# A change to a kernel

A Trainium2 kernel in raw Bass. Each change is traced through the code before it is run; then its result is given, and at the end why.

## The inputs

From the reference program:

~~~python
kernel_name = 'mk_seq_preln_d1_jaxref_r8_2e1bd5'
_drawn_inputs = setup_inputs
def setup_inputs(seed: int=0):
    np.random.seed(seed)
    _w = jnp.asarray
    def _L0_attn_setup():
        import math
        import jax, jax.numpy as jnp
        import numpy as np
        H = 16
        EPS = 1e-06
        def _rmsnorm(x, w):
            xf = x.astype(jnp.float32)
            y = xf * jax.lax.rsqrt(jnp.mean(xf * xf, axis=-1, keepdims=True) + EPS)
            return (y * w).astype(x.dtype)
        key = jax.random.key(seed)
        ks = jax.random.split(key, 4)
        B, S, D = (4, 192, 256)
        return {'x': jax.random.normal(ks[0], (B, S, D), jnp.float32), 'w_qkv': jax.random.normal(ks[1], (D, 3 * D), jnp.float32) * (1.0 / math.sqrt(D)), 'b_qkv': jnp.zeros((3 * D,), jnp.float32), 'q_ln_w': jnp.ones((D,), jnp.float32), 'k_ln_w': jnp.ones((D,), jnp.float32), 'w_out': jax.random.normal(ks[2], (D, D), jnp.float32) * (1.0 / math.sqrt(D)), 'b_out': jnp.zeros((D,), jnp.float32)}
    _L0_attn_in = _L0_attn_setup()
    def _L0_ffn_setup():
        import jax, jax.numpy as jnp
        import numpy as np
        HIDDEN = 256
        INTER = 688
        LUT_SIZE = 16
        def _ghost_linear(x, idx, lut):
            w = lut[idx]
            return jnp.einsum('bsh,oh->bso', x, w)
        key = jax.random.key(seed)
        k_x, k_lut, k_g, k_u, k_d = jax.random.split(key, 5)
        x = jax.random.normal(k_x, (2, 512, HIDDEN), dtype=jnp.float32)
        lut = jax.random.normal(k_lut, (LUT_SIZE,), dtype=jnp.float32) * 0.02
        gate_idx = jax.random.randint(k_g, (INTER, HIDDEN), 0, LUT_SIZE, dtype=jnp.int32)
        up_idx = jax.random.randint(k_u, (INTER, HIDDEN), 0, LUT_SIZE, dtype=jnp.int32)
        down_idx = jax.random.randint(k_d, (HIDDEN, INTER), 0, LUT_SIZE, dtype=jnp.int32)
        return {'x': x, 'lut': lut, 'gate_idx': gate_idx, 'up_idx': up_idx, 'down_idx': down_idx}
    _L0_ffn_in = _L0_ffn_setup()
    _d = {'L0_attn_x': _L0_attn_in['x'], 'L0_attn_w_qkv': _L0_attn_in['w_qkv'], 'L0_attn_b_qkv': _L0_attn_in['b_qkv'], 'L0_attn_q_ln_w': _L0_attn_in['q_ln_w'], 'L0_attn_k_ln_w': _L0_attn_in['k_ln_w'], 'L0_attn_w_out': _L0_attn_in['w_out'], 'L0_attn_b_out': _L0_attn_in['b_out'], 'L0_ffn_lut': _L0_ffn_in['lut'], 'L0_ffn_gate_idx': _L0_ffn_in['gate_idx'], 'L0_ffn_up_idx': _L0_ffn_in['up_idx'], 'L0_ffn_down_idx': _L0_ffn_in['down_idx']}
    _x0 = _d['L0_attn_x']
    _d['L0_attn_x'] = jax.random.normal(jax.random.fold_in(jax.random.key(seed), 1), (4, 1024, 256), dtype=_x0.dtype)
    del _x0
    return _d
def setup_inputs(seed=0):
    import zlib
    import numpy as np
    out = dict(_drawn_inputs(seed))
    spreads = {'L0_attn_b_qkv': (0.0, 0.1),
     'L0_attn_q_ln_w': (1.0, 0.6),
     'L0_attn_k_ln_w': (1.0, 0.587),
     'L0_attn_b_out': (0.0, 0.1)}
    factors = {}
    for name, (base, spread) in spreads.items():
        noise = np.random.default_rng([zlib.crc32(name.encode()), seed]).standard_normal(out[name].shape)
        drawn = base * np.exp(spread * noise) if base else spread * noise
        out[name] = jnp.asarray(drawn.astype(out[name].dtype))
    for name, factor in factors.items():
        out[name] = (out[name] * factor).astype(out[name].dtype)
    return out
~~~

## The kernel

This version passes the check below. Parts that the changes do not touch are left out, as marked.

~~~python
import struct
from contextlib import ExitStack
import concourse.bass as bass
from concourse import mybir
F32 = mybir.dt.float32
F32R = mybir.dt.float32r
BF16 = mybir.dt.bfloat16
I32 = mybir.dt.int32
ALU = mybir.AluOpType
ACT = mybir.ActivationFunctionType
AX_X = mybir.AxisListType.X
P = 128
BANK = 512
# ... lines 14 to 16 left out
class Tally:
    def __init__(self, eng):
        self.eng, self.seen = eng, {}
    def __call__(self, sem, by=1):
        name = sem.name
        self.seen[name] = (sem, self.seen.get(name, (sem, 0))[1] + by)
        return self.seen[name][1]
    def count(self, sem):
        return self.seen.get(sem.name, (sem, 0))[1]
    def settle(self):
        self.eng.drain()
        for sem, n in self.seen.values():
            self.eng.sem_inc(sem, -n)
        self.seen = {}
def layer_kernel(nc, x, w_qkv, b_qkv, q_ln_w, k_ln_w, w_out, b_out, lut, gate_idx, up_idx, down_idx, out):
    B, S, D = x.shape
    H = 16
    HD = D // H
    INTER = gate_idx.shape[0]
    NLUT = lut.shape[0]
    KD = D // P
    RT = S // P
    GH = 4
    NG = H // GH
    QC = 256
    NQC = S // QC
# ... lines 43 to 45 left out
    KROWS = NTERM * HD
    SROWS = KROWS + 3
    OC = (INTER + P - 1) // P
    OCP = OC * P
    LAST = INTER - (OC - 1) * P
    WCOLS = 2 * KD * OCP + OC * D
    UP0, DOWN0 = KD * OCP, 2 * KD * OCP
    NCH = WCOLS // BANK
    LUTB = NCH // (B - 1)
# ... lines 55 to 60 stand in the diff
    CHUNK_END = {UNITS.index((qc, 2 * qc + 1)): qc for qc in range(NQC)}
    def is_diag(l):
        qc, kt = UNITS[l]
        return kt >= 2 * qc
# ... lines 65 to 79 left out
    FILL_LEAD = 6
# ... lines 81 to 98 left out
    def place_jobs(carry, nxt):
        jobs = {u: [] for u in range(NG * NU)}
        if carry:
            for u, job in zip([0, 2, 5, 6], TAIL, strict=True):
                jobs[u].append(job + ("before",))
        for g in range(NG):
            for l, qc in CHUNK_END.items():
                u = NU * g + l + (4 if qc == NQC - 2 else 3)
                if u < NG * NU:
                    jobs[u].append(("C", g, qc))
            if g < NG - 1 or nxt:
                jobs[NU * g + CUT_UNIT + 1].append(("N", (g + 1) % NG))
        if nxt:
            free = [u for u in range(STATS_UNITS[-1] + 2, 3 * NU - FILL_LEAD - 7) if not jobs[u]]
            for u, step in zip(free, STEPS, strict=False):
                jobs[u] += step
            assert len(free) >= len(STEPS)
        for t, u in zip(range(EARLY_V, RT), [1, 3, 6, 8, 14, 15], strict=True):
            jobs[u].append(("V", t))
        g0 = (NG - 1) * NU
        for u, job in [(5, ("OT", 0)), (6, ("OP", 0)), (7, ("OP", 1)), (9, ("OT", 1)), (10, ("OP", 2)),
                       (11, ("OP", 3)), (16, ("OT", 2)), (17, ("OP", 4)), (18, ("OP", 5))]:
            jobs[g0 + u].append(job)
# ... lines 122 to 134 stand in the diff
                  for carry, nxt in ((False, True), (True, True), (True, False))}
    with ExitStack() as ctx:
        def sb(name, shape, dt=F32):
            return ctx.enter_context(nc.sbuf_tensor(name, shape, dt))
        def sem(name):
            return ctx.enter_context(nc.semaphore(name))
        ident = sb("ident", [P, P])
        identb = sb("identb", [P, P], BF16)
        causal = sb("causal", [P, BANK], BF16)
        wqkv = sb("wqkv", [P, KD, 3 * D])
        wout = sb("wout", [P, KD, D])
# ... lines 146 to 151 left out
        xnT = sb("xnT", [P, KD, S])
        stats = sb("stats", [P, RT, 6])
# ... lines 154 to 170 left out
        attn = sb("attn", [P, RT, D])
# ... lines 172 to 175 left out
        wlook = sb("wlook", [P, WCOLS])
# ... lines 177 to 188 left out
        whi = sb("whi", [P, WCOLS], F32R)
        wlo = sb("wlo", [P, WCOLS], F32R)
        xTh = sb("xTh", [P, 2, KD, CH], F32R)
        xTl = sb("xTl", [P, 2, KD, CH], F32R)
# ... lines 193 to 195 left out
        x2_dram = nc.dram_tensor("x2_scratch", (B * S, D), F32, kind="Internal").ap()
        sc = ctx.enter_context(nc.psum_tensor("sc", [P, 2, GH, QC], F32))
        mx = ctx.enter_context(nc.psum_tensor("mx", [P, 2, BANK], F32))
        ov = ctx.enter_context(nc.psum_tensor("ov", [P, BANK], F32))
        ms = ctx.enter_context(nc.psum_tensor("ms", [P, BANK], F32))
# ... lines 201 to 203 left out
        class Banks:
            def __init__(self):
                self.turn, self.turns = 0, None
            def of(self, *use):
                if self.turns is None:
                    k = self.turn % len(PROLOGUE)
                    self.turn += 1
                    return k, PROLOGUE[k]
                k = self.turns[use]
                return k, RING[k]
# ... lines 214 to 218 left out
        xin_used = sem("xin_used")
        xn_ready, xn_free = sem("xn_ready"), sem("xn_free")
        bank_free = [sem(f"bank_free{i}") for i in range(4)]
        misc_act, misc_dve = sem("misc_act"), sem("misc_dve")
        var_ready, rstd_ready = sem("var_ready"), sem("rstd_ready")
# ... lines 224 to 235 left out
        x2_ready = sem("x2_ready")
        x2_stored = [sem("x2_stored0"), sem("x2_stored1")]
        picked_ready, picked_free, lut_done = sem("picked_ready"), sem("picked_free"), sem("lut_done")
        dve_self, pool_self = sem("dve_self"), sem("pool_self")
        f_x2_in = [sem("f_x2_in0"), sem("f_x2_in1")]
        f_x2_used = sem("f_x2_used")
        f_w_ready, f_w_hi = sem("f_w_ready"), sem("f_w_hi")
        stacks_read = sem("stacks_read")
        f_xn_ready = sem("f_xn_ready")
        f_tr_ready, f_xhi_ready, f_xT_ready = sem("f_tr_ready"), sem("f_xhi_ready"), sem("f_xT_ready")
        f_gu_ready, f_silu_ready, f_gu_free, f_h_ready = sem("f_gu_ready"), sem("f_silu_ready"), sem("f_gu_free"), sem("f_h_ready")
        f_y_ready, f_y_free, f_out_ready = sem("f_y_ready"), sem("f_y_free"), sem("f_out_ready")
        f_stored = [sem("f_stored0"), sem("f_stored1")]
        x_rows = x.rearrange("b (t p) d -> b p t d", p=P)
        x_flat = x.rearrange("b s d -> (b s) d")
        out_flat = out.rearrange("b s d -> (b s) d")
        x2f = xin[:, :, :].rearrange("p (c t) d -> p c t d", c=2)
# ... lines 253 to 259 stand in the diff
        idx_gub = probs[:, :, :, :].rearrange("p a h q -> p (a h q)").bitcast(BF16)[:, 0:2 * OC * D].rearrange("p (g c d) -> p g c d", g=2, c=OC)
        idx_downb = attn[:, :, :].rearrange("p t d -> p (t d)").bitcast(BF16)[:, 0:KD * INTER].rearrange("p (h n) -> p h n", h=KD)
        IDX_BANKS = []
        for i in range(2):
            for k in range(KD):
                IDX_BANKS.append((P, (i * KD + k) * OCP, INTER,
                                  [idx_gub[0:min(P, INTER - c * P), i, c, k * P:(k + 1) * P] for c in range(OC)]))
        for c0, c1 in ((0, 4), (4, OC - 1), (OC - 1, OC)):
            rows = min(P, INTER - c0 * P)
            IDX_BANKS.append((rows, DOWN0 + c0 * D, (c1 - c0) * D,
                              [idx_downb[:, h, c * P:c * P + rows] for c in range(c0, c1) for h in range(KD)]))
        bias_row = attn[0:3, 0:4, :].rearrange("p a d -> p (a d)")
        bias_rest = attn[0:3, 4:8, :].rearrange("p a d -> p (a d)")
        bias_cut = parts[0:3, :, 0, :]
        GB = [scf[:, 0:BANK], scf[:, BANK:2 * BANK]]
        UB = [scf[:, 2 * BANK:3 * BANK], scf[:, 3 * BANK:4 * BANK]]
        YB = [mx[:, 0, :], mx[:, 1, :]]
        TB = [ov[:, :], ms[:, :]]
        block = ctx.enter_context(nc.Block())
        @block.sync
        def _(sp):
            n = Tally(sp)
            sp.dma_start(bias_row[:, 0:3 * D], b_qkv.partition_broadcast(3)).then_inc(bias_in, 16)
            sp.dma_start(bias_row[:, 3 * D:], b_out.partition_broadcast(3)).then_inc(bias_in, 16)
            sp.dma_start(xin[:, :, :], x_rows[0]).then_inc(x_in, 16)
            sp.dma_start(wqkv[:, :, :], w_qkv.rearrange("(k p) n -> p k n", p=P)).then_inc(weights_in, 16)
            sp.wait_ge(bias_cut_ready, 1)
            for i in range(3):
                sp.dma_start(bias[i:i + 1, :], bias_cut[i:i + 1, i, :]).then_inc(bias_placed, 16)
            sp.dma_start(lnw[:, 0:D], q_ln_w.partition_broadcast(P)).then_inc(consts_in, 16)
            sp.dma_start(lnw[:, D:], k_ln_w.partition_broadcast(P)).then_inc(consts_in, 16)
            sp.dma_start(wout[:, :, :], w_out.rearrange("(k p) n -> p k n", p=P)).then_inc(weights_in, 16)
            sp.dma_start(lut_sb[:, :], lut.partition_broadcast(P)).then_inc(consts_in, 16)
            def parts_out(quarters):
                for i in quarters:
                    sp.wait_ge(parts_ready, n(parts_ready))
                    cols = slice(i * S // 4, (i + 1) * S // 4)
                    sp.dma_start(parts_dram[:, :, :, cols].rearrange("i a p s -> p i a s"),
                                 parts[:, :, :, cols]).then_inc(parts_stored, 16)
                if 3 in quarters:
                    sp.wait_ge(parts_stored, n(parts_stored, 4 * 16))
            def stack(g):
                p0 = (g % 2) * (GH * HD)
                for dst, half, terms in ((qs[g], g // 2, Q_PART), (ks[g], 2 + g // 2, K_PART)):
                    for j, part in enumerate(terms):
                        sp.dma_start(dst[HD * j:HD * (j + 1), :, :],
                                     parts_dram[part, half, p0:p0 + GH * HD, :].rearrange("(h d) s -> d h s", h=GH)
                                     ).then_inc(stack_ready[g], 16)
            def shift(g):
                sp.wait_ge(mcutT_ready, n(mcutT_ready))
                for i in range(3):
                    sp.dma_start(qs[g][KROWS + i:KROWS + i + 1, :, :].rearrange("p h (t n) -> p (h t) n", n=P),
                                 mcutT[32 * i:32 * (i + 1), :]).then_inc(shift_ready, 16)
            def x2_out(r0, t):
                sp.wait_ge(x2_ready, n(x2_ready))
                sp.dma_start(x2_dram[bass.ds(r0 + t * P, P), :], x2t[:, t % 2, :]).then_inc(x2_stored[t % 2], 16)
            sp.sem_inc(stack_free, 1)
            parts_out(range(4))
            for g in range(NG - 1):
                stack(g)
            shift(0)
            def body(b, carry, nxt):
# ... lines 322 to 327 stand in the diff
                    for t in (RT - 2, RT - 1):
                        x2_out((b - 1) * S, t)
                shift(1)
# ... lines 331 to 333 left out
                if nxt:
                    sp.wait_ge(stack_free, n(stack_free))
# ... lines 336 to 338 left out
                if nxt:
                    sp.wait_ge(stack_free, n(stack_free))
                    stack(1)
                    sp.wait_ge(stack_free, n(stack_free))
                    stack(2)
                else:
                    sp.wait_ge(stack_free, n(stack_free, NG - 1))
                r0 = b * S
                for t in range(2):
                    sp.dma_start(xres[:, t, :], x_flat[bass.ds(r0 + t * P, P), :]).then_inc(xres_in[t], 16)
                for t in range(RT - 2 if nxt else RT):
# ... lines 350 to 352 left out
                    if t + 2 < RT:
                        sp.dma_start(xres[:, t % 2, :],
                                     x_flat[bass.ds(r0 + (t + 2) * P, P), :]).then_inc(xres_in[t % 2], 16)
                n.settle()
            n.settle()
            body(0, False, True)
# ... lines 359 to 369 stand in the diff
                    for t in range(TC):
                        sp.wait_ge(f_out_ready, n(f_out_ready))
                        sp.dma_start(out_flat[bass.ds(r0 + t * P, P), :], yt[:, t % 2, :]).then_inc(f_stored[t % 2], 16)
                    if more:
                        sp.wait_ge(f_x2_used, n(f_x2_used))
                        sp.dma_start(x2f[:, c], x2_dram[bass.ds(r0 + 2 * CH, CH), :].rearrange("(t p) d -> p t d", p=P)
                                     ).then_inc(f_x2_in[c], 16)
                n.settle()
            with sp.Fori(0, NCHUNK // 2 - 1) as i:
# ... lines 379 to 381 left out
        def _(pool):
            n = Tally(pool)
            nc.gpsimd.memset(ident[:, :], 0.0).then_inc(pool_self, 1)
# ... lines 385 to 395 left out
            pool.drain().then_inc(made, 1)
            def last_part(t):
                pool.wait_ge(p2_ready, n(p2_ready))
                r = rest[:, t % 2, :].rearrange("p (a r) -> p a r", a=4)
                cols = slice(t * P, (t + 1) * P)
                nc.gpsimd.tensor_tensor(parts[:, 2, :, cols], r, parts[:, 1, :, cols],
                                        ALU.subtract).then_inc(rest_free, 1)
                if t % 2 == 1:
                    pool.drain().then_inc(parts_ready, 1)
            def roots_of_rows(m):
                pool.wait_ge(var_ready, n(var_ready))
                nc.gpsimd.tensor_tensor(rstd[:, 0:m], var[:, 0:m], minus_half[:, 0:m], ALU.pow).then_inc(rstd_ready, 1)
# ... lines 408 to 413 left out
            pool.sem_inc(pool_self, -3)
# ... lines 415 to 426 left out
            n.settle()
            def body(b, carry, nxt):
                jobs = place_jobs(carry, nxt)
                step = 0
                for u in range(NG * NU):
# ... lines 432 to 437 left out
                    for job in jobs.get(u - 2, []):
                        if job[0] == "T":
                            last_part(job[1])
                    for job in jobs.get(u - 1, []):
                        if job[0] == "K":
# ... lines 443 to 448 stand in the diff
                        w = wlook[:, bass.ds((b * LUTB + i) * BANK, BANK)]
                        nc.gpsimd.tensor_tensor(w, w, picked[:, step % 2, :], ALU.add).then_inc(picked_free, 1)
                        step += 1
                n.settle()
# ... lines 453 to 462 stand in the diff
                n.settle()
            roots_of_rows(TC)
        @block.scalar
        def _(act):
            n = Tally(act)
            def x_part(t):
                act.wait_ge(misc_act, n(misc_act))
                k, m = banks.of("X", t)
                nc.scalar.copy(xnT[:, :, t * P:(t + 1) * P],
                               m[:, 0:D].rearrange("p (k r) -> p k r", k=KD)).then_inc(bank_free[k], 1)
            def v_part(t):
                act.wait_ge(misc_act, n(misc_act))
                k, m = banks.of("V", t)
                nc.scalar.copy(vaug[:, t, :, 0:HD],
                               m[:, 0:D].rearrange("p (h c) -> p h c", h=H)).then_inc(bank_free[k], 1)
            def qk_part(i, t):
                act.wait_ge(misc_act, n(misc_act))
                k, m = banks.of("QK"[i], t)
                nc.scalar.copy(qkraw[:, t % 2, i * D:(i + 1) * D], m[:, 0:D])
                last = nc.scalar.activation(sqj[:, i, :], m[:, 0:D], ACT.Square, accum_out=ss[:, t % 2, i:i + 1])
                if i == 0:
                    last.then_inc(bank_free[k], 1)
                else:
                    last.then_inc(ss_ready, 1)
                    act.drain().then_inc(bank_free[k], 1)
            def t_part(t):
                act.wait_ge(misc_act, n(misc_act))
# ... lines 490 to 496 left out
            banks = Banks()
            full = (OC - 1) * P
            for i, src in enumerate((gate_idx, up_idx)):
                act.dma_start(idx_gu[:, i, 0:OC - 1, :], src[0:full, :].rearrange("(c p) d -> p c d", p=P)).then_inc(idx_in, 16)
                act.dma_start(idx_gu[0:LAST, i, OC - 1, :], src[full:, :]).then_inc(idx_in, 16)
# ... lines 502 to 516 left out
            for i in range(2):
                nc.scalar.copy(idx_gub[:, i, 0:OC - 1, :], idx_gu[:, i, 0:OC - 1, :])
                nc.scalar.copy(idx_gub[0:LAST, i, OC - 1, :], idx_gu[0:LAST, i, OC - 1, :])
            nc.scalar.copy(idx_downb[:, :, :], idx_down[:, :, :]).then_inc(idx_cast, 1)
            for seq, (rows, c0, cols, _) in enumerate(IDX_BANKS):
                act.wait_ge(idx_bank, seq + 1)
                nc.scalar.copy(idxT[0:rows, c0:c0 + cols],
                               PROLOGUE[seq % 4].bitcast(BF16)[0:rows, 0:cols]).then_inc(idx_bank_free, 1)
            act.wait_ge(vaug_made, 1)
            banks.turns = START_TURNS
# ... lines 527 to 532 stand in the diff
                def out_chunk(u):
                    act.wait_ge(av_done, u + 1)
                    c = u // NU * NQC + CHUNK_END[u % NU]
                    nc.scalar.copy(oT[:, c % 2, :], ov[:, 0:QC]).then_inc(oT_ready, 1)
                def job_part(job):
                    kind = job[0]
                    if kind == "V":
                        v_part(job[1])
                    elif kind == "X":
                        x_part(job[1])
                    elif kind in "QK":
# ... lines 544 to 549 stand in the diff
                        nc.scalar.copy(attnT[:, :, :, :].rearrange("p t k r -> p (t k r)"), m).then_inc(bank_free[k], 1)
                for u in range(NG * NU):
                    l = u % NU
                    if u >= 2:
# ... lines 554 to 562 left out
                    for job in jobs.get(u - 2, []):
                        if job[0] == "T":
                            second_part(job[1])
                    for job in jobs.get(u - 1, []):
                        job_part(job)
                for job in jobs[NG * NU - 1]:
                    job_part(job)
                out_chunk(NG * NU - 1)
                for job in [] if nxt else TAIL:
                    job_part(job)
                n.settle()
# ... lines 574 to 597 stand in the diff
            ffn_pair(False)
        @block.vector
        def _(dve):
            n = Tally(dve)
# ... lines 602 to 604 left out
            def signal(s):
                nc.vector.engine_nop().then_inc(s, 1)
            banks = Banks()
            nc.vector.memset(ones3[:, :], 1.0)
            nc.vector.memset(mfull[:, :], LEAST)
            for c in [k * OCP for k in range(2 * KD)]:
                nc.vector.memset(idxT[:, c + INTER:c + OCP], -1.0)
            nc.vector.memset(idxT[:, DOWN0 + (OC - 1) * D:], -1.0)
# ... lines 613 to 619 left out
            nc.vector.tensor_tensor(bias_cut[:, 2, :], bias_rest[:, :], bias_cut[:, 1, :],
                                    ALU.subtract).then_inc(bias_cut_ready, 1)
            def rows_var(m):
                own()
                for t in range(m):
                    nc.vector.bn_aggr(mv[:, t, :], stats[:, t, :])
                own()
                nc.vector.tensor_scalar(var[:, 0:m], mv[:, 0:m, 1], 1e-5, None, ALU.add).then_inc(var_ready, 1)
            def normed(to, row, t):
                return nc.vector.tensor_scalar(to, row, mv[:, t, 0:1], rstd[:, t:t + 1], ALU.subtract, ALU.mult)
# ... lines 630 to 636 left out
            def norm_tile(t):
                if t == 0:
                    dve.wait_ge(rstd_ready, n(rstd_ready))
                dve.wait_ge(xn_free, n(xn_free))
                normed(xn[:, t % 2, :], xin[:, t, :], t).then_inc(xn_ready, 1)
                if t == RT - 1:
                    signal(xin_used)
            def qk_norm(t):
                dve.wait_ge(rs_ready, n(rs_ready))
                for i in range(2):
                    last = nc.vector.scalar_tensor_tensor(
                        out=qkn[:, i * D:(i + 1) * D], in0=qkraw[:, t % 2, i * D:(i + 1) * D],
                        scalar=rs[:, t % 2, i:i + 1], in1=lnw[:, i * D:(i + 1) * D], op0=ALU.mult, op1=ALU.mult)
                last.then_inc(qkn_ready, 1)
            def t_part(t):
# ... lines 652 to 654 left out
                nc.vector.tensor_tensor(rest[:, t % 2, :].rearrange("p (a r) -> p a r", a=4),
                                        m.rearrange("p (a r) -> p a r", a=4),
                                        parts[:, 0, :, t * P:(t + 1) * P], ALU.subtract).then_inc(bank_free[k], 1)
                signal(r1_ready)
            def fill_part(group, f):
# ... lines 660 to 662 left out
                for qt, k0, w, col, diag in pieces:
                    src = m[:, col:col + w]
                    at = slice(h * RT + qt, h * RT + qt + 1)
                    if diag:
                        last = nc.vector.tensor_tensor_reduce(
                            out=maxj[:, k, col:col + w], in0=src, in1=causal[:, BANK - w:], scale=1.0, scalar=LEAST,
                            op0=ALU.add, op1=ALU.max, accum_out=mdiag[:, at])
                    else:
                        last = nc.vector.reduce_max(mfull[:, at], src, AX_X)
                last.then_inc(bank_free[k], 1)
            def cut_maxima():
# ... lines 674 to 684 left out
                nc.vector.tensor_tensor(mcut[:, 2, :], mrest[:, 1, :], mcut[:, 1, :],
                                        ALU.subtract).then_inc(mcut_ready, 1)
            def n_part(group):
                dve.wait_ge(misc_dve, n(misc_dve))
                k, m = banks.of("N", group)
                nc.vector.tensor_copy(mcutT[0:96, :], m[0:96, 0:P // 2].bitcast(BF16)).then_inc(bank_free[k], 1)
                signal(mcutT_ready)
            dve.sem_inc(xn_free, 2)
            dve.sem_inc(rest_free, 2)
# ... lines 694 to 701 left out
            for step in STEPS:
                for kind, t in step:
# ... lines 704 to 707 left out
                    if kind == "R":
                        qk_norm(t)
                    elif kind == "T":
                        t_part(t)
                    else:
                        banks.of(kind, t)
            n.settle()
            banks.turns = START_TURNS
# ... lines 716 to 718 left out
            n_part(0)
            for f in EARLY:
                fill_part(1, f)
            dve.sem_inc(picked_free, 2)
# ... lines 723 to 728 stand in the diff
                step = 0
                def job_part(job):
                    kind = job[0]
                    if kind == "T":
# ... lines 733 to 738 stand in the diff
                        g, qc = job[1:3]
                        dve.wait_ge(misc_dve, n(misc_dve))
                        k, m = banks.of(*job)
                        o = m[:, 0:2 * P].rearrange("p (t h c) -> p t h c", t=2, h=GH)
                        nc.vector.reciprocal(rden[:, qc % 2, :, :], o[:, :, :, HD])
                        own()
                        nc.vector.tensor_tensor(
                            attn[:, 2 * qc:2 * qc + 2, g * GH * HD:(g + 1) * GH * HD].rearrange("p t (h c) -> p t h c", h=GH),
                            o[:, :, :, 0:HD], rden[:, qc % 2, :, :].unsqueeze(3).broadcast_to([P, 2, GH, HD]),
                            ALU.mult).then_inc(bank_free[k], 1)
                    elif kind == "OP":
                        t = job[1]
                        dve.wait_ge(x2_stored[t % 2], n(x2_stored[t % 2], 16))
                        dve.wait_ge(xres_in[t % 2], n(xres_in[t % 2], 16))
                        dve.wait_ge(misc_dve, n(misc_dve))
                        k, m = banks.of(*job)
                        nc.vector.tensor_tensor(x2t[:, t % 2, :], m[:, 0:D], xres[:, t % 2, :],
                                                ALU.add).then_inc(bank_free[k], 1)
                        signal(x2_ready)
                for u in range(NG * NU):
# ... lines 759 to 768 left out
                    for job in [job for v in range(NG * NU) if max(v - 2, soon) == u for job in jobs[v]]:
                        if job[0] == "X":
                            norm_tile(job[1])
                    if nxt and l in LUT_UNITS:
                        i, j = step % LUTB, step // LUTB
                        dve.wait_ge(picked_free, n(picked_free))
                        nc.vector.tensor_scalar(picked[:, step % 2, :], idxT[:, bass.ds((b * LUTB + i) * BANK, BANK)],
# ... lines 776 to 778 left out
                for job in jobs[NG * NU - 1] + ([] if nxt else TAIL):
                    job_part(job)
                n.settle()
            body(0, False, True)
# ... lines 783 to 827 stand in the diff
                                                ALU.mult).then_inc(f_gu_free, 1)
# ... lines 829 to 836 stand in the diff
                        nc.vector.tensor_tensor(yt[:, t % 2, :], YB[t % 2][:, 0:D], x2f[:, c, t, :],
                                                ALU.add).then_inc(f_y_free, 1)
                        signal(f_out_ready)
                    if more:
                        signal(f_x2_used)
                n.settle()
# ... lines 843 to 845 left out
            for i in range(2):
                dve.wait_ge(f_stored[i], n(f_stored[i], 16))
        @block.tensor
        def _(pe):
            n = Tally(pe)
            banks, reads = Banks(), {}
            def take(*use):
                k, m = banks.of(*use)
                pe.wait_ge(bank_free[k], n(bank_free[k]))
                reads[use] = k, n.count(bank_free[k]) + 1
                return m
            def evacuated(*use):
                k, count = reads[use]
                pe.wait_ge(bank_free[k], count)
            def transpose_rows(t):
                m = take("X", t)
                pe.wait_ge(xn_ready, n(xn_ready))
                for h in range(KD):
                    last = nc.tensor.transpose(m[:, h * P:(h + 1) * P], xn[:, t % 2, h * P:(h + 1) * P], ident[:, :])
                last.then_inc(misc_act, 1)
            def project(kind, t):
# ... lines 867 to 869 left out
                for h in range(KD):
                    last = nc.tensor.matmul(m[:, 0:D], xnT[:, h, t * P:(t + 1) * P], wqkv[:, h, c0:c0 + D],
                                            start=False, stop=h == KD - 1)
                    if kind == "Q" and h == 0:
                        last.then_inc(xn_free, 1)
                last.then_inc(misc_act, 1)
# ... lines 876 to 878 left out
            def transpose_qk(t):
                m = take("T", t)
                pe.wait_ge(qkn_ready, n(qkn_ready))
                for a in range(4):
                    last = nc.tensor.transpose(m[:, a * P:(a + 1) * P], qkn[:, a * P:(a + 1) * P], ident[:, :])
                last.then_inc(misc_act, 1)
            def fill(group, f):
# ... lines 886 to 888 left out
                for qt, k0, w, col, _ in pieces:
                    last = nc.tensor.matmul(m[:, col:col + w], qs[g][0:KROWS, h, qt * P:(qt + 1) * P],
                                            ks[g][0:KROWS, h, k0:k0 + w], start=True, stop=True)
                last.then_inc(fill_ready, 1)
# ... lines 893 to 897 left out
            def scores(g, l, u):
# ... lines 899 to 903 left out
                for h in range(GH):
                    last = nc.tensor.matmul(sc[:, u % 2, h, 0:w], ks[g][0:SROWS, h, kt * P:(kt + 1) * P],
                                            qs[g][0:SROWS, h, q0:q0 + w], start=True, stop=True)
                last.then_inc(sc_ready, 1)
            for k in range(4):
                pe.sem_inc(bank_free[k], 1)
# ... lines 910 to 926 left out
            pe.sem_inc(idx_read, 1)
            for seq, (rows, _, _, blocks) in enumerate(IDX_BANKS):
# ... lines 929 to 931 left out
                for block in blocks:
                    last = nc.tensor.transpose(m[0:rows, col:col + block.shape[0]], block,
                                               identb[0:block.shape[0], 0:block.shape[0]])
                    col += block.shape[0]
                last.then_inc(idx_bank, 1)
            pe.wait_ge(idx_bank_free, len(IDX_BANKS))
            pe.wait_ge(stack_ready[0], n(stack_ready[0], 2 * NTERM * 16))
            banks.turns = START_TURNS
# ... lines 940 to 945 left out
            for f in EARLY:
                fill(1, f)
                if f == 2:
                    scores(0, 0, 0)
# ... lines 950 to 955 stand in the diff
                total = NG * NU
                def job_part(job):
                    kind = job[0]
                    if kind == "V":
                        project("V", job[1])
                    elif kind == "X":
                        transpose_rows(job[1])
                    elif kind == "Q":
                        queries(job[1])
                    elif kind == "K":
                        project("K", job[1])
                    elif kind == "T":
                        if job[1] == 0:
                            pe.wait_ge(stack_ready[NG - 1], n(stack_ready[NG - 1], 2 * NTERM * 16))
# ... lines 970 to 975 stand in the diff
                        if (g, qc) == (NG - 1, NQC - 1):
                            pe.wait_ge(oT_ready, n(oT_ready))
                        for i in range(2):
                            last = nc.tensor.transpose(m[:, i * P:(i + 1) * P],
                                                       oT[:, (g * NQC + qc) % 2, i * P:(i + 1) * P], ident[:, :])
                        last.then_inc(misc_dve, 1)
                    elif kind == "OT":
                        evacuated("C", NG - 1, *job[1:])
                        m = take(*job)
                        for i in range(2):
                            for k in range(KD):
                                last = nc.tensor.transpose(m[:, (i * KD + k) * P:(i * KD + k + 1) * P],
                                                           attn[:, 2 * job[1] + i, k * P:(k + 1) * P], ident[:, :])
                        last.then_inc(misc_act, 1)
                    elif kind == "OP":
# ... lines 991 to 993 left out
                        for k in range(KD):
                            last = nc.tensor.matmul(m[:, 0:D], attnT[:, job[1] % 2, k, :], wout[:, k, :],
                                                    start=False, stop=k == KD - 1)
                        last.then_inc(misc_dve, 1)
                for u in range(total):
                    g, l = divmod(u, NU)
                    fills = fills_of(u, nxt)
# ... lines 1001 to 1008 left out
                    if is_diag(l):
                        pe.sem_inc(exp_diag, 1)
# ... lines 1011 to 1025 left out
                    for h in range(GH):
                        last = nc.tensor.matmul(ov[32 * h:32 * (h + 1), QC - w:QC],
                                                vaug[:, kt, g * GH + h, :], probs[:, u % 2, h, 0:w],
                                                start=kt == 0, stop=kt == 2 * qc + 1)
                        if h == 0 and l == NU - 3:
                            last.then_inc(stack_free, 1)
                    last.then_inc(av_done, 1)
                    some_fills(len(fills))
# ... lines 1034 to 1037 left out
                n.settle()
            body(0, False, True)
            with pe.Fori(1, B - 1) as b:
                body(b, True, True)
# ... lines 1042 to 1059 stand in the diff
            def weight(at, width, high):
                return (whi if high else wlo)[:, at:at + width]
            def ffn_pair(more):
# ... lines 1063 to 1068 stand in the diff
                            for i, (k, wh, xh) in enumerate(terms):
# ... lines 1070 to 1077 stand in the diff
                                t = 2 * p + i
                                if 0 in pieces:
                                    pe.wait_ge(f_y_free, n(f_y_free))
                                for oc in pieces:
                                    if t == 0:
                                        pe.wait_ge(f_h_ready, n(f_h_ready))
                                    for j, (hh, wh) in enumerate(((1, 1), (0, 1), (1, 0))):
                                        last = nc.tensor.matmul(YB[i][:, 0:D], (hhi if hh else hlo)[:, oc, t * P:(t + 1) * P],
                                                                weight(DOWN0 + oc * D, D, wh), start=oc == 0 and j == 0,
                                                                stop=oc == OC - 1 and j == 2)
                                if OC - 1 in pieces:
                                    last.then_inc(f_y_ready, 1)
                    if ahead:
                        pe.wait_ge(f_xT_ready, n(f_xT_ready, 2))
                n.settle()
# ... lines 1093 to 1097 left out
def kernel(**inputs):
# ... lines 1099 to 1104 left out
    for name in _INS:
        a = _np.ascontiguousarray(inputs[name])
        arrays[f"in_{name}_dram"] = a
        args.append(nc.dram_tensor(f"in_{name}_dram", a.shape, _mybir.dt.from_np(a.dtype), kind="ExternalInput").ap())
    shape = inputs['L0_attn_x'].shape
    args.append(nc.dram_tensor("out_0_dram", shape, _mybir.dt.float32, kind="ExternalOutput").ap())
# ... lines 1111 to 1113 left out
~~~

## The check

Each version is built for the chip and then run in the instruction-level simulator with its race detector on. The run must end, and the outputs must be finite and agree with the reference within bounds. A version can fail by a data race, a semaphore race, a deadlock, NaN or inf, wrong values, a read of memory that it has not written, or a refusal by the build. The simulator fills memory that was never written with NaN and refuses most reads of bytes that still belong to an earlier tile. The race detector takes semaphore waits and drains, with what follows from them, as order. Queue order serves between TensorE's matmuls and transposes, except in the row-tile case below; on another engine it does not order a compute instruction's write after an earlier compute instruction's read, whatever the distance. It also counts as data races, when nothing orders them, two engines on one PSUM bank and 32-partition quadrant, reads included; two matmuls from different row tiles of one tiling mode into one bank and quadrant; and two Pool instructions in which different Q7 cores both read or both write the same 16 partitions, the cores being counted from each operand's start partition. A wait on an engine's compute instruction covers its earlier compute instructions. Most reads of SBUF or PSUM bytes last written under another tensor's name are refused, padding included.

## Change 1, to the kernel above

~~~diff
--- before.py
+++ after.py
@@ -55,6 +55,7 @@
     assert S == 4 * D and NCH % (B - 1) == 0 and RT == 8 and KD == 2 and D == 256
     CH = 512
     NCHUNK = B * S // CH
+    AHEAD = {OC - 2: 0, OC - 1: 1}
     TC = CH // P
     UNITS = [(qc, kt) for qc in range(NQC) for kt in range(2 * qc + 2)]
     NU = len(UNITS)
@@ -122,13 +123,19 @@
         if nxt:
             jobs[g0 + 13].append(("V", 0))
             jobs[g0 + 19].append(("V", 1))
+        else:
+            for u, job in [(-6, ("S", 0)), (-3, ("FN", 0)), (0, ("FT", 0)), (1, ("FT", 1))]:
+                jobs[g0 + u].append(job)
+            for i in range(NCH):
+                jobs[g0 - FILL_LEAD + i].append(("W", i))
         return jobs
+    NO_BANK = ("R", "S", "FN", "W")
     NRING = 3
     def turns(uses):
         return {use: i % NRING for i, use in enumerate(uses)}
     def unit_uses(u, carry, nxt):
         fills = [("fill", g, f) for g, f in fills_of(u, nxt)]
-        return fills[:1] + [job for job in place_jobs(carry, nxt)[u] if job[0] != "R"] + fills[1:]
+        return fills[:1] + [job for job in place_jobs(carry, nxt)[u] if job[0] not in NO_BANK] + fills[1:]
     START_TURNS = turns([("fill", 0, f) for f in range(NF)] + [("N", 0)] + [("V", t) for t in range(EARLY_V)]
                         + [("fill", 1, f) for f in EARLY])
     BODY_TURNS = {(carry, nxt): turns([use for u in range(NG * NU) for use in unit_uses(u, carry, nxt)] + TAIL)
@@ -253,7 +260,7 @@
         silu = probs[:, :, :, :].rearrange("p a h q -> p a (h q)")[:, :, 0:CH]
         hf = xnT[:, :, 0:CH]
         yt = x2t
-        xnf = attn[:, 0:TC, :]
+        xnf = [xnT[:, t // 2, S // 2 + t % 2 * D:S // 2 + (t % 2 + 1) * D] for t in range(TC)]
         idx_i = wlook[:, :].bitcast(I32)
         idx_gu = idx_i[:, 0:2 * OC * D].rearrange("p (g c d) -> p g c d", g=2, c=OC)
         idx_down = idx_i[:, 2 * OC * D:2 * OC * D + KD * INTER].rearrange("p (h n) -> p h n", h=KD)
@@ -322,6 +329,11 @@
                 if nxt:
                     sp.wait_ge(xin_used, n(xin_used))
                     sp.dma_start(xin[:, :, :], x_rows[b + 1]).then_inc(x_in, 16)
+                else:
+                    sp.wait_ge(xin_used, n(xin_used))
+                    for c in range(2):
+                        sp.dma_start(x2f[:, c], x2_dram[c * CH:(c + 1) * CH, :].rearrange("(t p) d -> p t d", p=P)
+                                     ).then_inc(f_x2_in[c], 16)
                 sp.wait_ge(stack_free, n(stack_free))
                 stack(NG - 1)
                 if carry:
@@ -359,11 +371,6 @@
             with sp.Fori(1, B - 1) as b:
                 body(b, True, True)
             body(B - 1, True, False)
-            for c in range(2):
-                sp.wait_ge(f_x2_used, n(f_x2_used))
-                sp.dma_start(x2f[:, c], x2_dram[c * CH:(c + 1) * CH, :].rearrange("(t p) d -> p t d", p=P)
-                             ).then_inc(f_x2_in[c], 16)
-            n.settle()
             def ffn_pair(i, more):
                 for c in range(2):
                     r0 = (2 * i + c) * CH
@@ -443,6 +450,8 @@
                             roots_of_qk(job[1])
                     if nxt and u == STATS_UNITS[-1] + 1:
                         roots_of_rows(RT)
+                    if ("S", 0) in jobs.get(u - 1, []):
+                        roots_of_rows(TC)
                     if nxt and l in LUT_UNITS:
                         i = step % LUTB
                         pool.wait_ge(picked_ready, n(picked_ready))
@@ -453,10 +462,8 @@
             body(0, False, True)
             with pool.Fori(1, B - 1) as b:
                 body(b, True, True)
+            pool.drain().then_inc(lut_done, 1)
             body(B - 1, True, False)
-            pool.drain().then_inc(lut_done, 1)
-            roots_of_rows(TC)
-            n.settle()
             with pool.Fori(0, NCHUNK // 2 - 1) as i:
                 roots_of_rows(TC)
                 roots_of_rows(TC)
@@ -527,6 +534,9 @@
             for t in range(EARLY_V):
                 v_part(t)
             n.settle()
+            def x_high(c, p, bank):
+                nc.scalar.copy(xTh[:, c, :, 2 * p * P:2 * (p + 1) * P].rearrange("p k (t r) -> p t k r", t=2),
+                               bank.rearrange("p (t k r) -> p t k r", t=2, k=KD)).then_inc(f_xhi_ready, 1)
             def body(b, carry, nxt):
                 jobs = place_jobs(carry, nxt)
                 banks.turns = BODY_TURNS[carry, nxt]
@@ -544,6 +554,12 @@
                         qk_part("QK".index(kind), job[1])
                     elif kind == "T":
                         t_part(job[1])
+                    elif kind == "FT":
+                        act.wait_ge(misc_act, n(misc_act))
+                        x_high(0, job[1], banks.of(*job)[1])
+                    elif kind == "W":
+                        cols = slice(job[1] * BANK, (job[1] + 1) * BANK)
+                        nc.scalar.copy(whi[:, cols], wlook[:, cols]).then_inc(f_w_hi, 1)
                     elif kind == "OT":
                         act.wait_ge(misc_act, n(misc_act))
                         k, m = banks.of(*job)
@@ -574,24 +590,16 @@
             body(0, False, True)
             with act.Fori(1, B - 1) as b:
                 body(b, True, True)
+            act.wait_ge(lut_done, 1)
             body(B - 1, True, False)
-            def x_high(c, p):
-                act.wait_ge(f_tr_ready, n(f_tr_ready))
-                nc.scalar.copy(xTh[:, c, :, 2 * p * P:2 * (p + 1) * P].rearrange("p k (t r) -> p t k r", t=2),
-                               TB[p].rearrange("p (t k r) -> p t k r", t=2, k=KD)).then_inc(f_xhi_ready, 1)
-            act.wait_ge(lut_done, 1)
-            act.wait_ge(stacks_read, 1)
-            nc.scalar.copy(whi[:, :], wlook[:, :]).then_inc(f_w_hi, 1)
-            for p in range(2):
-                x_high(0, p)
-            n.settle()
             def ffn_pair(more):
                 for c in range(2):
                     for oc in range(OC):
+                        if oc in AHEAD and (more or c == 0):
+                            act.wait_ge(f_tr_ready, n(f_tr_ready))
+                            x_high(1 - c, AHEAD[oc], TB[AHEAD[oc]])
                         act.wait_ge(f_gu_ready, n(f_gu_ready))
                         nc.scalar.activation(silu[:, oc % 2, :], GB[oc % 2], ACT.Silu).then_inc(f_silu_ready, 1)
-                        if oc in (2, 4) and (more or c == 0):
-                            x_high(1 - c, oc // 2 - 1)
                 n.settle()
             with act.Fori(0, NCHUNK // 2 - 1) as i:
                 ffn_pair(True)
@@ -723,6 +731,22 @@
             for i in range(2):
                 dve.sem_inc(x2_stored[i], 16)
             n.settle()
+            def chunk_stats(c):
+                dve.wait_ge(f_x2_in[c], n(f_x2_in[c], 16))
+                for t in range(TC):
+                    nc.vector.bn_stats(stats[:, t, :], x2f[:, c, t, :])
+                rows_var(TC)
+            def norm_rows(c):
+                dve.wait_ge(rstd_ready, n(rstd_ready))
+                for t in range(TC):
+                    normed(xnf[t], x2f[:, c, t, :], t).then_inc(f_xn_ready, 1)
+            def x_low(c, p, bank):
+                dve.wait_ge(f_xhi_ready, n(f_xhi_ready))
+                cols = slice(2 * p * P, 2 * (p + 1) * P)
+                return nc.vector.tensor_tensor(xTl[:, c, :, cols].rearrange("p k (t r) -> p t k r", t=2),
+                                               bank.rearrange("p (t k r) -> p t k r", t=2, k=KD),
+                                               xTh[:, c, :, cols].rearrange("p k (t r) -> p t k r", t=2).bitcast(F32),
+                                               ALU.subtract)
             def body(b, carry, nxt):
                 jobs = place_jobs(carry, nxt)
                 banks.turns = BODY_TURNS[carry, nxt]
@@ -733,6 +757,17 @@
                         t_part(job[1])
                     elif kind == "R":
                         qk_norm(job[1])
+                    elif kind == "S":
+                        chunk_stats(0)
+                    elif kind == "FN":
+                        norm_rows(0)
+                    elif kind == "FT":
+                        k, m = banks.of(*job)
+                        x_low(0, job[1], m).then_inc(bank_free[k], 1)
+                    elif kind == "W":
+                        dve.wait_ge(f_w_hi, n(f_w_hi))
+                        cols = slice(job[1] * BANK, (job[1] + 1) * BANK)
+                        nc.vector.tensor_tensor(wlo[:, cols], wlook[:, cols], whi[:, cols].bitcast(F32), ALU.subtract)
                     elif kind == "N":
                         n_part(job[1])
                     elif kind == "C":
@@ -783,45 +818,17 @@
             with dve.Fori(1, B - 1) as b:
                 body(b, True, True)
             body(B - 1, True, False)
-            for i in range(2):
-                dve.wait_ge(x2_stored[i], n(x2_stored[i], 16))
-            dve.wait_ge(lut_done, 1)
-            signal(stacks_read)
-            signal(f_x2_used)
-            signal(f_x2_used)
-            def chunk_stats(c):
-                dve.wait_ge(f_x2_in[c], n(f_x2_in[c], 16))
-                for t in range(TC):
-                    nc.vector.bn_stats(stats[:, t, :], x2f[:, c, t, :])
-                rows_var(TC)
-            def norm_rows(c):
-                dve.wait_ge(rstd_ready, n(rstd_ready))
-                for t in range(TC):
-                    normed(xnf[:, t, :], x2f[:, c, t, :], t).then_inc(f_xn_ready, 1)
-            def x_low(c, p):
-                dve.wait_ge(f_xhi_ready, n(f_xhi_ready))
-                cols = slice(2 * p * P, 2 * (p + 1) * P)
-                nc.vector.tensor_tensor(xTl[:, c, :, cols].rearrange("p k (t r) -> p t k r", t=2),
-                                        TB[p].rearrange("p (t k r) -> p t k r", t=2, k=KD),
-                                        xTh[:, c, :, cols].rearrange("p k (t r) -> p t k r", t=2).bitcast(F32),
-                                        ALU.subtract).then_inc(f_xT_ready, 1)
-            for i in range(2):
-                dve.sem_inc(f_stored[i], 16)
-            chunk_stats(0)
-            norm_rows(0)
-            dve.wait_ge(f_w_hi, 1)
-            nc.vector.tensor_tensor(wlo[:, :], wlook[:, :], whi[:, :].bitcast(F32), ALU.subtract).then_inc(f_w_ready, 1)
-            x_low(0, 0)
-            x_low(0, 1)
             n.settle()
             def ffn_pair(more):
                 for c in range(2):
                     ahead = more or c == 0
                     for oc in range(OC):
-                        if ahead and oc == 0:
+                        if ahead and oc == OC - 4:
                             chunk_stats(1 - c)
-                        if ahead and oc == 1:
+                        if ahead and oc == OC - 3:
                             norm_rows(1 - c)
+                        if ahead and oc in AHEAD:
+                            x_low(1 - c, AHEAD[oc], TB[AHEAD[oc]]).then_inc(f_xT_ready, 1)
                         dve.wait_ge(f_silu_ready, n(f_silu_ready))
                         nc.vector.tensor_tensor(hf[:, oc % 2, :], silu[:, oc % 2, :], UB[oc % 2], ALU.mult)
                         nc.vector.tensor_tensor(hhi[:, oc, :], silu[:, oc % 2, :], UB[oc % 2],
@@ -829,8 +836,6 @@
                         own()
                         nc.vector.tensor_tensor(hlo[:, oc, :], hf[:, oc % 2, :], hhi[:, oc, :].bitcast(F32),
                                                 ALU.subtract).then_inc(f_h_ready, 1)
-                        if ahead and oc in (2, 4):
-                            x_low(1 - c, oc // 2 - 1)
                     for t in range(TC):
                         dve.wait_ge(f_stored[t % 2], n(f_stored[t % 2], 16))
                         dve.wait_ge(f_y_ready, n(f_y_ready))
@@ -950,6 +955,13 @@
                     scores(0, 1, 1)
             evacuated("V", EARLY_V - 1)
             n.settle()
+            def transpose_pair(p, bank, done):
+                for i in range(2):
+                    pe.wait_ge(f_xn_ready, n(f_xn_ready))
+                    for k in range(KD):
+                        last = nc.tensor.transpose(bank[:, (i * KD + k) * P:(i * KD + k + 1) * P],
+                                                   xnf[2 * p + i][:, k * P:(k + 1) * P], ident[:, :])
+                last.then_inc(done, 1)
             def body(b, carry, nxt):
                 jobs = place_jobs(carry, nxt)
                 banks.turns = BODY_TURNS[carry, nxt]
@@ -970,6 +982,8 @@
                         transpose_qk(job[1])
                     elif kind == "N":
                         transpose_maxima(job[1])
+                    elif kind == "FT":
+                        transpose_pair(job[1], take(*job), misc_act)
                     elif kind == "C":
                         g, qc = job[1:3]
                         m = take(*job)
@@ -1042,18 +1056,6 @@
             body(B - 1, True, False)
             for k in range(NRING):
                 pe.wait_ge(bank_free[k], 1)
-            def transpose_pair(c, p):
-                for i in range(2):
-                    t = 2 * p + i
-                    pe.wait_ge(f_xn_ready, n(f_xn_ready))
-                    for k in range(KD):
-                        last = nc.tensor.transpose(TB[p][:, (i * KD + k) * P:(i * KD + k + 1) * P],
-                                                   xnf[:, t, k * P:(k + 1) * P], ident[:, :])
-                last.then_inc(f_tr_ready, 1)
-            transpose_pair(0, 0)
-            transpose_pair(0, 1)
-            pe.wait_ge(f_w_ready, 1)
-            pe.wait_ge(f_xT_ready, n(f_xT_ready, 2))
             pe.sem_inc(f_gu_free, 2)
             pe.sem_inc(f_y_free, 2)
             n.settle()
@@ -1063,6 +1065,8 @@
                 for c in range(2):
                     ahead = more or c == 0
                     for oc in range(OC):
+                        if ahead and oc in AHEAD:
+                            transpose_pair(AHEAD[oc], TB[AHEAD[oc]], f_tr_ready)
                         pe.wait_ge(f_gu_free, n(f_gu_free))
                         for col0, dst in ((0, GB[oc % 2]), (UP0, UB[oc % 2])):
                             terms = [(k, wh, xh) for k in range(KD) for wh, xh in ((1, 1), (0, 1), (1, 0))]
@@ -1070,8 +1074,6 @@
                                 last = nc.tensor.matmul(dst, weight(col0 + k * OCP + oc * P, P, wh), (xTh if xh else xTl)[:, c, k, :],
                                                         start=i == 0, stop=i == len(terms) - 1)
                         last.then_inc(f_gu_ready, 1)
-                        if ahead and oc in (1, 3):
-                            transpose_pair(1 - c, oc // 2)
                     for p in range(TC // 2):
                         for pieces in (range(OC - 1), range(OC - 1, OC)):
                             for i in range(2):
~~~

### Trace

1. The hunks in order, with INTER=688, OC=6, OCP=768, WCOLS=4608, NCH=9, LUTB=3, NU=20 and g0=60.
 - Constants: adds `AHEAD = {4: 0, 5: 1}`.
 - `place_jobs`, last body only: S at unit 54, FN at 57, FT at 60 and 61, W at 54 to 62. `NO_BANK` excludes R, S, FN and W from the ring.
 - `xnf` moves from `attn` to columns 512 to 1023 of `xnT`.
 - SP: the first two `x2f` loads move into the last body, behind `xin_used`. The old loads behind `f_x2_used` go.
 - Pool: `roots_of_rows(TC)` runs at unit 55, and `lut_done` is raised before the last body.
 - ACT: `x_high` takes a bank. `whi` is written in nine chunks, `lut_done` is waited for early, and the `stacks_read` wait goes.
 - DVE: helpers move up, with new S, FN, FT and W jobs. The block after the last body is removed, and the order inside `ffn_pair` changes.
 - PE: `transpose_pair` is generalised. The `f_w_ready` and `f_xT_ready` waits before the FFN go.

2. Job lists. Does a new kind fall into a wrong branch? ACT tests `kind in "QK"`. "S", "W", "FN" and "FT" are not substrings of "QK". PE matches kinds by equality, so S, FN and W do nothing there. Closed by those tests.

3. Ring. FT uses a bank and is not in `NO_BANK`, so `BODY_TURNS[True, False]` has it. PE takes it once, ACT reads it after `misc_act`, and DVE reads it after `f_xhi_ready` and then does `.then_inc(bank_free[k], 1)`. There is one release per take, and the two readers are ordered. A pair fills 4*128 = 512 fp32 columns, one bank. Closed.

4. `xnf` in `xnT`. Is any `xnT` column from 512 up still read at unit 57? V jobs end at unit 15 in the last body, and there are no X, Q or K jobs. DVE has waited on later PE work, such as the C jobs through `misc_dve`, before FN. `hf` uses columns 0 to 511, which are disjoint. Closed.

5. `x2f` load. Is there an increment for the last body's `sp.wait_ge(xin_used, n(xin_used))`? `norm_tile(7)` in body 2 signals `xin_used`. The old last body did not wait for it, so one count remained. It is now used.
 Are rows 0 to 1023 of `x2_dram` stored by then? Tiles 6 and 7 of batch 0 go out in body 1. DVE's OP 0 and OP 1 waits on `x2_stored` in body 1 cover them, and body 2's `xin_used` follows those waits. Closed.

6. Statistics. DVE S raises `var_ready`, Pool at unit 55 waits for it and raises `rstd_ready`, and DVE FN at unit 57 waits for that. `own()` stands before `bn_aggr` and before the `var` write. One pool call matches one DVE wait. In the FFN, Pool's two calls per pair and one at the end match `chunk_stats`, which runs for both chunks when `more` and for c=0 only otherwise. Closed.

7. Weights. `wlook` is final after body 2, and ACT's `lut_done` wait precedes the first W. DVE waits for `f_w_hi` per chunk, so it inherits that order. Nine chunks of 512 columns cover 4608. PE reads `wlo` after `pe.wait_ge(bank_free[k], 1)` on every ring bank. The last release of the TAIL is DVE's OP, later than all W and FT writes in DVE, and a wait covers earlier instructions of that engine. The removed `f_w_ready` is replaced by this. Closed for the written data.

8. The removed `stacks_read` wait suggests that `whi` may share bytes with the stacks. At unit 54 group 2 is still scoring, and group 3 follows. The allocation lines 177 to 188 are left out, so an overlap cannot be shown or excluded. Left open.

9. FFN pipeline order. At oc=2 DVE does `chunk_stats(1 - c)`, and at oc=3 `norm_rows(1 - c)`. At oc=4 PE transposes pair 0 before its gate matmuls, ACT does `x_high` before silu 4, and DVE does `x_low` before its silu wait. PE's wait at oc=4 needs DVE's oc=3 norm, which needs silu 2 consumed and Pool's roots. None of that needs PE's oc=4. The same holds at oc=5. PE's `f_gu_free` and `f_y_free` credits of 2 remain. No cycle here.

10. The removed DVE block, wait by wait and increment by increment.
 - The two `f_x2_used` signals matched SP's two removed waits. Balanced.
 - `stacks_read` and `f_w_ready` lose both sides.
 - `dve.wait_ge(x2_stored[i], ...)` guarded `x2t`, which `yt` reuses, against the last stores of batch 3.
 - `dve.sem_inc(f_stored[i], 16)` for i in 0, 1 was the initial credit of the output slots. Is it restored in an added line? The added DVE lines hold `chunk_stats`, `norm_rows`, `x_low`, the job branches and the reordered calls. None touches `f_stored`. The kept `dve.sem_inc(x2_stored[i], 16)` acts on other semaphores.

11. First trip of the output loop, c=0, t=0. DVE runs `dve.wait_ge(f_stored[t % 2], n(f_stored[t % 2], 16))`, so it wants `f_stored0 >= 16`. Only SP's store raises it: `sp.dma_start(out_flat..., yt[:, t % 2, :]).then_inc(f_stored[t % 2], 16)`. Before that store SP runs `sp.wait_ge(f_out_ready, n(f_out_ready))`, wanting 1. `f_out_ready` is raised by `signal(f_out_ready)` in DVE, after the same wait and the `yt` add. DVE therefore waits for SP and SP for DVE.

12. Could another credit sit in a line that is left out? In the version that passes, the counts close with the removed one. DVE takes 16 per tile, and the final `dve.wait_ge(f_stored[i], n(f_stored[i], 16))` takes the surplus of 16 per slot left by the credit. A second credit would let DVE overwrite `yt` while its store is in flight, and would leave that final wait short of the last store. So no second one stands elsewhere.

13. The lost `x2_stored` wait would also leave the first `yt` write unordered after the batch 3 stores from `x2t`. That write lies behind the wait of step 11 and is never reached. Step 12's count also rules out a middle or last trip, as no output tile is stored.

14. Weighing. The missing initial credit on `f_stored` stops DVE at the first output tile on every schedule, with SP blocked on `f_out_ready`. PE then stalls too, for lack of further `f_y_free`. The `whi` question of step 8 would come earlier in time, but rests on an allocation that cannot be seen. The forecast is a hang in the first FFN chunk.

Verdict before the run: it deadlocks (chance of passing: 3 in 100).

### Result

The version deadlocked.

~~~text
DeadlockException: Deadlock detected!
simulate(): machine quiescent with 49 timeline(s) still parked — deadlock:
  core 0 I-10367: parked on SemWait { wait: SyncWait { sync_type: semaphore, id: 174, ant_name: Some("f_out_ready"), wait_mode: sem_ge_imm, wait_value: Some(1), wait_reg: None }, receive_overhead_ns: 0 }
  core 0 I-1217: parked on SemWait { wait: SyncWait { sync_type: semaphore, id: 122, ant_name: Some("var_ready"), wait_mode: sem_ge_imm, wait_value: Some(2), wait_reg: None }, receive_overhead_ns: 35 }
  core 0 I-2507: parked on SemWait { wait: SyncWait { sync_type: semaphore, id: 168, ant_name: Some("f_gu_ready"), wait_mode: sem_ge_imm, wait_value: Some(7), wait_reg: None }, receive_overhead_ns: 8 }
[cut]
~~~

## Trying a fix

Steps 10 to 12 found it: SP's wait for `f_out_ready` at 1 is the message's first line. The cut message also shows waits for `var_ready` at 2 and `f_gu_ready` at 7, stalled behind DVE. The `x2_stored` wait of step 13 also needs restoring.

~~~diff
--- before.py
+++ after.py
@@ -819,4 +819,7 @@
                 body(b, True, True)
             body(B - 1, True, False)
+            for i in range(2):
+                dve.wait_ge(x2_stored[i], n(x2_stored[i], 16))
+                dve.sem_inc(f_stored[i], 16)
             n.settle()
             def ffn_pair(more):
~~~

Sixteen on each `f_stored` slot admits the first two output tiles and leaves the surplus that the last wait takes. The `x2_stored` wait takes the 16 left per slot and orders `yt`, and later `x2_dram` loads, after batch 3's stores. Both counts match the earlier version. The remaining risk is step 8: the early `whi` write may overlap stacks in left-out lines, although this run got past it without a refused read. Chance of passing: 85 in 100.

The patched version passed the check.

The patched version passed, so the slot credits end the hang and step 8's possible overlap, which rests on left-out lines, broke nothing the check sees; it was not run on a chip. The patch cures the fault and keeps the early weight and first-chunk work. It gives up only the removal of the two `x2_stored` waits. No run had the credits without these waits, so the need for the waits rests on reading.

## Why change 1 failed

The rule comes from the code: a wait whose only increment lies behind it needs a starting credit. Before the change, `dve.sem_inc(f_stored[i], 16)` gave it. For the second fault, a slot reused under the name `yt` may be written only after the `x2_stored` count of its last store. A chip would hang on the missing credit too, since the only stores that raise the semaphore wait for DVE, which waits for them; that was not run.

The trace in hindsight. The forecast before the first run was right. Step 10 found the deleted credit, step 11 ran the cycle between DVE and SP, and step 12 excluded a second credit by counting the surplus at the final wait.

Step 7 rested on a left-out line: the contents of `TAIL` are not printed, so the order of its last release was inferred. The patched version has no wait on `f_w_ready` and passes, so the check accepts the order that stands there.

Step 8's doubt is settled as far as the check goes: the patched version has no wait on `stacks_read`, and writes `whi` as early as the failing one. Steps 10 and 13 noted the second fault, the lost `x2_stored` wait, which the hang hid. Step 10 set out to go wait by wait but left out the removed `dve.wait_ge(lut_done, 1)`; for `wlook` that order now reaches DVE through `f_w_hi`, as step 7 says.

To carry over. When a change deletes a prologue block whose work moved elsewhere, list every `sem_inc` credit and every wait in it, and find for each one a new home or the reason why it is no longer needed. A slot semaphore raised only by the consumer's store needs a starting credit that does not itself lie behind the producer's first wait, unless the first use of each slot does not wait.
